# A change to a kernel

A Trainium2 kernel in raw Bass. Each change is traced through the code before it is run; then its result is given, and at the end why.

## The inputs

From the reference program:

~~~python
kernel_name = 'mk_early_fusion_d1_tok_img256_r4_e97e09'
~~~

The reference program's inputs, by name, type and shape:

~~~text
x: float32 [32, 1, 224, 224]
txt: float32 [32, 32, 64]
L0_tok_W: float32 [64, 64]
L0_tok_b: float32 [64]
L0_attn_Wq: float32 [64, 64]
L0_attn_bq: float32 [64]
L0_attn_Wk: float32 [64, 64]
L0_attn_bk: float32 [64]
L0_attn_Wv: float32 [64, 64]
L0_attn_bv: float32 [64]
L0_ffn_router_w1: float32 [64, 32]
L0_ffn_router_b1: float32 [32]
L0_ffn_router_w2: float32 [32, 6]
L0_ffn_router_b2: float32 [6]
L0_ffn_expert_w1: float32 [6, 64, 64]
L0_ffn_expert_b1: float32 [6, 64]
L0_ffn_expert_w2: float32 [6, 64, 64]
L0_ffn_expert_b2: float32 [6, 64]
L0_ffn_expert_w3: float32 [6, 64, 64]
L0_ffn_expert_b3: float32 [6, 64]
~~~

## The kernel

This version passes the check below. Parts that the changes do not touch are left out, as marked.

~~~python
from contextlib import ExitStack
import concourse.bass as bass
from concourse import mybir
F32 = mybir.dt.float32
F32R = mybir.dt.float32r
ALU = mybir.AluOpType
ACT = mybir.ActivationFunctionType
AX = mybir.AxisListType
P = 128
BATCH = 32
D = 64
IMG = 224
PATCH = 8
SIDE = IMG // PATCH
WP2 = SIDE // 4
HROW = IMG // 2
TXT = 32
NIMG = SIDE * SIDE // 2
TOK = SIDE * SIDE + TXT
HALF = TOK // 2
ROWS = 102
TT = HALF // ROWS
G = 2 * TT
NT = -(-TOK // P)
E_ = 6
RH = 32
PAIRS = E_ // 2
CHUNKS = 2 * PAIRS
EPS = 1e-5
SCALE = D ** -0.5
BIG = 3.0e38
RING = 3
LAG = dict(X=0, E=1, A=2, B=3, P=4, T=5, F=6)
DEPTH = max(LAG.values())
WORK = 5
def width(t):
    return min(P, TOK - P * t)
def score_tiles(j):
    return ((0,), (1,), (2,), (3, 4), (5,), (6,), ())[j]
def bank_users(j):
    out = []
    if j < CHUNKS:
        out += [("F", "hidden1", j)]
    out += [("B", "scores_t", j, 0), ("B", "scores_t", j, 1)]
    if j < CHUNKS:
        out += [("F", "spread", j), ("F", "hidden2", j)]
    if j == 0:
        out += [("E", "embed"), ("P", "attn", 0), ("P", "attn", 1)]
    out += [("A", "scores", t, h) for t in score_tiles(j) for h in (0, 1)]
    out += {
        0: [],
        1: [("E", "tokens"), ("T", "router", 0), ("T", "router", 1)],
        2: [("X", "patches"), ("T", "logits")],
        3: [("A", "values")],
        4: [("P", "norm2", 0), ("P", "norm2", 1), ("E", "norm1", 0), ("E", "norm1", 1)],
        5: [("E", "query", 0), ("E", "query", 1)],
        6: [("A", "shifted", 0), ("A", "shifted", 1), ("T", "weights", 0), ("T", "weights", 1),
            ("F", "back")],
    }[j]
    return out
class Use:
    def __init__(self, bank, filled, drained, step):
        self.bank, self.filled_at, self.drained_at, self.step = bank, filled, drained, step
    def filled(self):
        return self.filled_at + self.step.turn * self.step.filled_per_turn
    def drained(self):
        return self.drained_at + self.step.turn * self.step.drained_per_turn[self.bank]
    def read(self):
        return self.drained() + 1
class Step:
    def __init__(self, at, turn=0):
        self.at, self.turn = at, turn
    def runs(self, stage):
        return 0 <= self.at - LAG[stage] < BATCH
    def ring(self, stage):
        return (self.at - LAG[stage]) % RING
    def image(self, stage):
        return self.at - LAG[stage] + RING * self.turn
    def has(self, stage, back):
        return self.at - LAG[stage] - back >= 0
    def count(self, stage, each, part=None, back=0):
        b = self.at - LAG[stage] - back
        return b * each + (each if part is None else part) + self.turn * (RING * each)
    def ring_dma(self, stage, back=0):
        return 16 * ((self.at - LAG[stage] - back) // RING + 1) + self.turn * 16
FIRST_LOOPED = DEPTH + 1
TURNS = (BATCH - FIRST_LOOPED) // RING
AFTER_LOOP = FIRST_LOOPED + TURNS * RING
LAST = BATCH + DEPTH
def plan():
    uses, filled, drained = {}, 0, [0] * WORK
    in_step = [name for j in range(NT) for name in bank_users(j)]
    def walk(steps):
        nonlocal filled
        for s in steps:
            at = (s - FIRST_LOOPED) % RING * len(in_step)
            for n, (stage, *name) in enumerate(in_step):
                if Step(s).runs(stage):
                    bank = (at + n) % WORK
                    uses[s, tuple(name)] = (bank, filled + 1, drained[bank])
                    filled += 1
                    drained[bank] += 1
    walk(range(FIRST_LOOPED))
    before, were = filled, list(drained)
# ... lines 105 to 110 left out
    walk(range(AFTER_LOOP, LAST))
    return uses, per_turn, drained_per_turn
USES, FILLED_PER_TURN, DRAINED_PER_TURN = plan()
Step.filled_per_turn = FILLED_PER_TURN
Step.drained_per_turn = DRAINED_PER_TURN
def use(step, *name):
    return Use(*USES[step.at, name], step)
def last_use(step, *name):
    if step.at != AFTER_LOOP and step.at != FIRST_LOOPED:
        return Use(*USES[step.at - 1, name], step)
    turns = 1 if step.at == FIRST_LOOPED else 1 - TURNS
    at = FIRST_LOOPED + RING - 1
    bank, filled, drained = USES[at, name]
    return Use(bank, filled - turns * FILLED_PER_TURN, drained - turns * DRAINED_PER_TURN[bank], step)
for _name in (("query", 1), ("shifted", 1), ("weights", 1), ("norm2", 1), ("values",)):
    _u = last_use(Step(FIRST_LOOPED), *_name)
    assert (_u.bank, _u.filled_at, _u.drained_at) == USES[FIRST_LOOPED - 1, _name]
def run_steps(eng, body):
    for s in range(FIRST_LOOPED):
        body(Step(s))
    with eng.Fori(0, TURNS) as turn:
        for u in range(RING):
            body(Step(FIRST_LOOPED + u, turn))
    for s in range(AFTER_LOOP, LAST):
        body(Step(s))
def encoder_kernel(nc, x, txt, tok_W, tok_b, Wq, bq, Wk, bk, Wv, bv, r_w1, r_b1, r_w2, r_b2,
                   e_w1, e_b1, e_w2, e_b2, e_w3, e_b3, out):
    ctx = ExitStack()
    with ctx:
        def sb(name, shape, dt=F32):
            return ctx.enter_context(nc.sbuf_tensor(name, shape, dt))
        def sem(name):
            return ctx.enter_context(nc.semaphore(name))
        work = [ctx.enter_context(nc.psum_tensor(f"work{k}", [P, 512], F32)) for k in range(WORK)]
        ps_attn = ctx.enter_context(nc.psum_tensor("ps_attn", [P, 2, 512], F32))
        ps_moe = ctx.enter_context(nc.psum_tensor("ps_moe", [P, 512], F32))
# ... lines 147 to 155 left out
        NF = 2 * D + 2 * RH + E_ * D
        QC, VC, RC, EC = 0, D, 2 * D, 2 * D + 2 * RH
# ... lines 158 to 187 left out
        sq = {k: sb(f"sq{k}", [ROWS, G * D]) for k in (1, 2)}
        xn = {k: sb(f"xn{k}", [ROWS, G, 2 * D]) for k in (1, 2)}
        pair1 = sb("pair1", [P, RING, TOK], F32R)
        pair2 = sb("pair2", [P, RING, TOK], F32R)
        query_hi = sb("query_hi", [P, RING, TOK], F32R)
        values = sb("values", [P, RING, NT, D + 1])
        row_max = sb("row_max", [P, NT, 2])
        minus_max = sb("minus_max", [P, NT])
        max_diag = sb("max_diag", [P, TOK], F32R)
        shifted = [sb("shifted_hi", [P, RING, TOK], F32R), sb("shifted_lo", [P, RING, TOK], F32R)]
        probs = sb("probs", [P, 3, TOK])
        attn_t = sb("attn_t", [D + 1, TOK])
# ... lines 200 to 233 left out
        filled = sem("filled")
        drained = [sem(f"drained{k}") for k in range(WORK)]
        by_patch_ready = sem("by_patch_ready")
        patches_ready = sem("patches_ready")
        total_ready = {k: sem(f"total_ready{k}") for k in (1, 2)}
        norm_step = {k: sem(f"norm_step{k}") for k in (1, 2)}
        var_step = {k: sem(f"var_step{k}") for k in (1, 2)}
        hi1_ready = sem("hi1_ready")
        hi2_ready = sem("hi2_ready")
        max_ready = sem("max_ready")
        diag_ready = sem("diag_ready")
        shifted_hi = sem("shifted_hi")
# ... lines 246 to 255 left out
        EXPO_AT, GAP_AT, WEIGHTS_AT, ROUTE = 14, 17, 22, 25
        N_LOADS = 33
        N_CONSTS = 16 + E_
        N_PREP = 20
        block = ctx.enter_context(nc.Block())
        def groups(ap):
            return ap.rearrange("p (g d) -> p g d", d=D)
        def wide(stat_ap, n=D):
            return stat_ap.unsqueeze(2).broadcast_to([ROWS, G, n])
        def wait_read(eng, u):
            eng.wait_ge(drained[u.bank], u.read())
        @block.sync
        def _(sp):
            def load(dst, src):
                sp.dma_start(dst, src).then_inc(weights_loaded, 16)
# ... lines 271 to 292 left out
            def load_image(S):
                if S.has("X", RING):
                    sp.wait_ge(by_patch_ready, S.count("X", 1, back=RING))
                    sp.wait_ge(patches_ready, S.count("X", 1, back=RING))
                b = S.image("X")
                k = S.ring("X")
                rows = x[b, 0].rearrange("(r p) w -> r p w", p=PATCH)
                for h in range(2):
                    sp.dma_start(pixels[h * SIDE:(h + 1) * SIDE, k, :].rearrange("r (p w) -> r p w", p=PATCH),
                                 rows[:, :, h * HROW:(h + 1) * HROW]).then_inc(pixels_loaded[k], 16)
                sp.dma_start(text[:, k, :], txt[b].rearrange("(r p) d -> r (p d)", p=2)
                             ).then_inc(text_loaded[k], 16)
            def body(S):
                if S.runs("X"):
                    load_image(S)
                if S.runs("F"):
                    b = S.image("F")
                    k = S.ring("F")
                    wait_read(sp, use(S, "back"))
                    sp.dma_start(out[b].rearrange("(t r p) d -> r t (p d)", t=TT, r=ROWS),
                                 result[:, k, :].rearrange("r (t q) -> r t q", t=TT)
                                 ).then_inc(stored[k], 16)
# ... lines 315 to 318 left out
        def _(pool):
# ... lines 320 to 350 left out
            def norm(S, stage, k, x_ap):
                step = norm_step[k]
                total, mean = stat[k][:2]
                pool.wait_ge(total_ready[k], S.count(stage, 1))
                if S.has(stage, 1):
                    pool.wait_ge(var_step[k], S.count(stage, 2, 1, back=1))
                pool.tensor_tensor(mean[:, :], total[:, :], one_of_d[0:ROWS, :], ALU.mult).then_inc(step, 1)
                pool.wait_ge(step, S.count(stage, 5, 1))
                pool.tensor_tensor(groups(xc[k][:, :]), groups(x_ap), wide(mean[:, :]), ALU.subtract
                                   ).then_inc(step, 1)
                pool.wait_ge(step, S.count(stage, 5, 2))
                pool.tensor_tensor(sq[k][:, :], xc[k][:, :], xc[k][:, :], ALU.mult).then_inc(step, 1)
            def norm_end(S, stage, k):
                step = norm_step[k]
                _, _, _, var, rstd = stat[k]
                pool.wait_ge(var_step[k], S.count(stage, 2))
                pool.tensor_tensor(rstd[:, :], var[:, :], minus_half[0:ROWS, :], ALU.pow).then_inc(step, 1)
                pool.wait_ge(step, S.count(stage, 5, 4))
                if S.has(stage, 1):
                    pool.wait_ge({1: hi1_ready, 2: hi2_ready}[k], S.count(stage, 2, back=1))
                both = [ROWS, G, 2, D]
                pool.tensor_tensor(xn[k][:, :, :].rearrange("p g (k d) -> p g k d", k=2),
                                   groups(xc[k][:, :]).unsqueeze(2).broadcast_to(both),
                                   rstd[:, :].unsqueeze(2).unsqueeze(3).broadcast_to(both), ALU.mult
# ... lines 375 to 381 left out
                            if t == 0 and S.has("A", 1):
                                pool.wait_ge(shifted_hi, S.count("A", 2, back=1))
                            pool.tensor_tensor(max_diag[0:n, t * P:t * P + n], ident[0:n, 0:n],
                                               minus_max[0:n, t:t + 1].broadcast_to([n, n]), ALU.mult
                                               ).then_inc(diag_ready, 1)
                    if j == 0 and S.runs("P"):
                        for i in range(2):
                            wait_read(pool, use(S, "attn", i))
                        pool.tensor_tensor(h2[:, S.ring("P"), :], attn[:, :], h1[:, S.ring("P"), :],
                                           ALU.add).then_inc(h2_ready, 1)
                    if j == 1 and S.runs("P"):
                        norm(S, "P", 2, h2[:, S.ring("P"), :])
                    if j == 2:
                        if S.runs("E"):
                            norm(S, "E", 1, h1[:, S.ring("E"), :])
                        if S.runs("P"):
                            norm_end(S, "P", 2)
                    if j == 3 and S.runs("E"):
                        norm_end(S, "E", 1)
            run_steps(pool, body)
        @block.tensor
        def _(pe):
            pe.wait_ge(weights_loaded, 16 * N_LOADS)
            pe.wait_ge(consts_made, N_CONSTS)
            pe.transpose(ps_moe[:, 0:D], raw_tok[:, :], ident[0:D, 0:D])
            pe.matmul(ps_moe[0:D, P:2 * P], raw_first[:, QC:QC + D], center[:, :], start=True, stop=True)
            pe.matmul(ps_moe[0:D, 2 * P:3 * P], raw_k[:, :], center[:, :], start=True, stop=True)
            pe.matmul(ps_attn[:, 0, 0:EC], center[:, :], raw_first[:, 0:EC], start=True, stop=True)
            pe.matmul(ps_attn[:, 1, 0:NF - EC], center[:, :], raw_first[:, EC:NF], start=True, stop=True
                      ).then_inc(prep_filled, 1)
            pe.wait_ge(prep_copied, 4)
            pe.matmul(work[0][:, 0:P], query_t[:, :], key_t[:, :], start=True, stop=True
                      ).then_inc(prep_filled, 1)
            pe.wait_ge(prep_copied, N_PREP)
            def take(S, *name, after=()):
                u = use(S, *name)
                least = {u.bank: u.drained()} if u.drained_at > 0 else {}
                for v in after:
                    if v.bank != u.bank or v.drained_at + 1 > u.drained_at:
                        least[v.bank] = v.read()
                for bank, count in least.items():
                    pe.wait_ge(drained[bank], count)
                return work[u.bank]
            def two_passes(dst, w, c, n, rhs):
                pe.matmul(dst, w[0][:, c:c + n], rhs, start=True, stop=False)
                return pe.matmul(dst, w[1][:, c:c + n], rhs, start=False, stop=True)
            def attend(S, t):
                n = width(t)
                for h in range(2):
                    wait_read(pe, use(S, "scores_t", t, h))
                    if t == 0 and S.has("B", 1):
                        pe.wait_ge(attn_copied, S.count("B", 2, h + 1, back=1))
                    pe.matmul(ps_attn[0:D + 1, h, 0:HALF], values[0:n, S.ring("B"), t, :],
                              probs[0:n, t % 3, h * HALF:(h + 1) * HALF],
                              start=(t == 0), stop=(t == NT - 1)).then_inc(attended, 1)
            def experts_out(S, c):
                h, q = divmod(c, PAIRS)
                wait_read(pe, use(S, "spread", c))
                if q == 0 and (h == 1 or S.has("F", 1)):
                    pe.wait_ge(moe_copied, S.count("F", 2, h, back=0))
                pe.matmul(ps_moe[0:D, 0:HALF], w3[:, q, :], scaled[:, c % 2, :], start=(q == 0), stop=False)
                if q == PAIRS - 1:
                    pe.matmul(ps_moe[0:D, 0:HALF], b3[:, :],
                              weights_t[:, S.ring("F"), h * HALF:(h + 1) * HALF],
                              start=False, stop=True).then_inc(chunk_done, 1)
            def body(S):
                for j in range(NT):
                    h, q = divmod(j, PAIRS)
                    cols = slice(h * HALF, (h + 1) * HALF)
                    if j < CHUNKS and S.runs("F"):
                        bank = take(S, "hidden1", j)
                        two_passes(bank[:, 0:HALF], first_w, EC + q * P, P, pair2[:, S.ring("F"), cols]
                                   ).then_inc(filled, 1)
                    if S.runs("B"):
                        n, k = width(j), S.ring("B")
                        for half in range(2):
                            bank = take(S, "scores_t", j, half,
                                        after=[last_use(S, "shifted", half), last_use(S, "values")]
                                        if j == 0 else [])
                            for part in range(2):
                                mm = pe.matmul(bank[0:n, 0:HALF], pair1[:, k, j * P:j * P + n],
                                               shifted[part][:, k, half * HALF:(half + 1) * HALF],
                                               start=(part == 0), stop=(part == 1))
                            mm.then_inc(filled, 1)
                    if j >= 1 and S.runs("F"):
                        experts_out(S, j - 1)
                    if j < CHUNKS and S.runs("F"):
                        bank = take(S, "spread", j, after=[last_use(S, "weights", h)])
                        pe.matmul(bank[:, 0:HALF], pick[:, q * P:(q + 1) * P],
                                  weights_t[:, S.ring("F"), cols], start=True, stop=True
# ... lines 472 to 491 left out
                    if S.runs("A"):
                        k = S.ring("A")
                        for t in score_tiles(j):
                            n = width(t)
                            for h in range(2):
                                bank = take(S, "scores", t, h,
                                            after=[last_use(S, "query", 0), last_use(S, "query", 1)]
                                            if (t, h) == (0, 0) else [])
                                pe.matmul(bank[0:n, 0:HALF], query_hi[:, k, t * P:t * P + n],
                                          pair1[:, k, h * HALF:(h + 1) * HALF],
                                          start=True, stop=True).then_inc(filled, 1)
                    if j == 1 and S.runs("E"):
# ... lines 504 to 508 left out
                    if j == 1 and S.runs("T"):
                        k = S.ring("T")
                        for h in range(2):
                            bank = take(S, "router", h, after=[last_use(S, "norm2", h)])
                            two_passes(bank[0:2 * RH, 0:HALF], first_w, RC, 2 * RH,
                                       pair2[:, k, h * HALF:(h + 1) * HALF]).then_inc(filled, 1)
                    if j == 2 and S.runs("X"):
                        k = S.ring("X")
                        pe.wait_ge(by_patch_ready, S.count("X", 1))
                        pe.wait_ge(text_loaded[k], S.ring_dma("X"))
                        bank = take(S, "patches")
                        n = 2 * SIDE
                        pe.matmul(bank[:, 0:n], by_patch[:, 0:P], ident[0:n, 0:n], start=True, stop=True)
                        for w in range(1, WP2):
                            pe.transpose(bank[:, w * n:(w + 1) * n], by_patch[:, w * P:(w + 1) * P],
                                         ident[0:n, 0:n])
                        pe.transpose(bank[:, NIMG:HALF], text[:, k, :], ident[0:TXT // 2, 0:TXT // 2]
                                     ).then_inc(filled, 1)
                    if j == 2 and S.runs("T"):
                        bank = take(S, "logits", after=[use(S, "router", 0), use(S, "router", 1)])
                        for g in range(G):
                            mm = pe.matmul(bank[0:ROWS, g * 2 * E_:(g + 1) * 2 * E_],
                                           routed[:, g * ROWS:(g + 1) * ROWS], router2[:, :],
                                           start=True, stop=True)
                        mm.then_inc(filled, 1)
                    if j == 3 and S.runs("A"):
                        k = S.ring("A")
                        bank = take(S, "values")
                        for t in range(NT):
                            n = width(t)
                            for part in range(2):
                                mm = pe.matmul(bank[0:n, t * D:(t + 1) * D],
                                               pair1[:, k, t * P:t * P + n],
                                               first_w[part][:, VC:VC + D],
                                               start=(part == 0), stop=(part == 1))
                        mm.then_inc(filled, 1)
                    if j == 4 and S.runs("P"):
                        pe.wait_ge(norm_step[2], S.count("P", 5))
                        turn_tokens(S, "norm2", xn[2])
                    if j == 4 and S.runs("E"):
                        pe.wait_ge(norm_step[1], S.count("E", 5))
                        turn_tokens(S, "norm1", xn[1])
                    if j == 5 and S.runs("E"):
                        k = S.ring("E")
                        for h in range(2):
                            bank = take(S, "query", h, after=[use(S, "norm1", h)])
                            two_passes(bank[:, 0:HALF], score_w, 0, P, pair1[:, k, h * HALF:(h + 1) * HALF]
                                       ).then_inc(filled, 1)
                    if j == 6:
                        if S.runs("A"):
                            k = S.ring("A")
                            pe.wait_ge(diag_ready, S.count("A", NT))
                            for h in range(2):
                                cols = slice(h * HALF, (h + 1) * HALF)
                                bank = take(S, "shifted", h)
                                for part in range(2):
                                    pe.matmul(bank[:, 0:HALF], score_w[part][:, :], pair1[:, k, cols],
                                              start=(part == 0), stop=False)
                                pe.matmul(bank[:, 0:HALF], ones_r[:, :], max_diag[:, cols],
                                          start=False, stop=True).then_inc(filled, 1)
                        if S.runs("B"):
                            attend(S, NT - 1)
                        if S.runs("T"):
                            pe.wait_ge(route_step, S.count("T", ROUTE))
                            for i in range(2):
                                bank = take(S, "weights", i)
                                for g in range(G // 2):
                                    mm = pe.transpose(bank[0:4 * E_, g * ROWS:(g + 1) * ROWS],
                                                      wts_pair[:, i * (G // 2) + g, :],
                                                      ident[0:ROWS, 0:ROWS])
                                mm.then_inc(filled, 1)
                        if S.runs("F"):
                            pe.wait_ge(moe_copied, S.count("F", 2))
                            bank = take(S, "back")
                            pe.matmul(bank[0:ROWS, 0:D], moe_t[:, 0:ROWS], ident[0:D, 0:D],
                                      start=True, stop=True)
                            for g in range(1, G):
                                mm = pe.transpose(bank[0:ROWS, g * D:(g + 1) * D],
                                                  moe_t[:, g * ROWS:(g + 1) * ROWS], ident[0:D, 0:D])
                            mm.then_inc(filled, 1)
            def turn_tokens(S, name, src):
                for i in range(2):
                    bank = take(S, name, i)
                    for g in range(G // 2):
                        mm = pe.transpose(bank[:, g * ROWS:(g + 1) * ROWS], src[:, i * (G // 2) + g, :],
                                          ident[0:ROWS, 0:ROWS])
                    mm.then_inc(filled, 1)
            run_steps(pe, body)
        @block.scalar
        def _(act):
            act.wait_ge(weights_loaded, 16 * N_LOADS)
            def body(S):
                for j in range(NT):
# ... lines 602 to 614 left out
                    if S.runs("F"):
                        if j in (PAIRS, NT - 1):
                            h = 0 if j == PAIRS else 1
                            act.wait_ge(chunk_done, S.count("F", 2, h + 1))
                            act.activation(moe_t[:, h * HALF:(h + 1) * HALF], ps_moe[0:D, 0:HALF], ACT.Copy
# ... lines 620 to 624 left out
                                           bias=b2[:, j % PAIRS:j % PAIRS + 1]
                                           ).then_inc(drained[u.bank], 1)
                    if j == 4 and S.runs("T"):
                        act.wait_ge(route_step, S.count("T", ROUTE, EXPO_AT))
                        act.activation(expo[:, :, :], expo[:, :, :], ACT.Exp).then_inc(expo_ready, 1)
                    if j == 5 and S.runs("T"):
                        act.wait_ge(route_step, S.count("T", ROUTE, GAP_AT))
                        act.activation(gap_exp[:, :], gap[:, :], ACT.Exp).then_inc(gap_ready, 1)
                    if j == 0 and S.runs("E"):
                        u = use(S, "embed")
                        act.wait_ge(filled, u.filled())
                        act.activation(embed_t[:, 0:NIMG], work[u.bank][:, 0:NIMG], ACT.Identity,
                                       bias=tok_bias[:, :]).then_inc(drained[u.bank], 1)
                    if j == 1 and S.runs("E"):
                        u = use(S, "tokens")
                        act.wait_ge(filled, u.filled())
                        if S.has("E", RING):
                            act.wait_ge(h2_ready, S.count("E", 1, back=RING))
                        act.activation(h1[:, S.ring("E"), :], work[u.bank][0:ROWS, :], ACT.Copy
                                       ).then_inc(drained[u.bank], 1)
                    if j == 1 and S.runs("T"):
                        for h in range(2):
                            u = use(S, "router", h)
                            act.wait_ge(filled, u.filled())
                            act.activation(routed[:, h * HALF:(h + 1) * HALF],
                                           work[u.bank][0:2 * RH, 0:HALF], ACT.Relu
                                           ).then_inc(routed_hi, 1)
                    if j == 2:
                        if S.runs("X"):
                            u = use(S, "patches")
                            act.wait_ge(filled, u.filled())
                            act.activation(patches[:, :].rearrange("p (r h w) -> p w h r", h=2, w=WP2),
                                           work[u.bank][:, 0:NIMG].rearrange("p (w h r) -> p w h r", h=2, w=WP2),
                                           ACT.Copy).then_inc(patches_ready, 1)
                            act.activation(embed_t[:, NIMG:HALF], work[u.bank][:, NIMG:HALF], ACT.Copy
                                           ).then_inc(drained[u.bank], 1)
                    if j == 4:
                        if S.runs("P"):
                            high_half(S, "P", "norm2", pair2, hi2_ready)
                        if S.runs("E"):
                            high_half(S, "E", "norm1", pair1, hi1_ready)
                    if j == 5:
                        if S.runs("E"):
                            for h in range(2):
                                u = use(S, "query", h)
                                act.wait_ge(filled, u.filled())
                                act.activation(query_hi[:, S.ring("E"), h * HALF:(h + 1) * HALF],
                                               work[u.bank][:, 0:HALF], ACT.Copy
                                               ).then_inc(drained[u.bank], 1)
                    if j == 6:
                        if S.runs("A"):
                            for h in range(2):
                                u = use(S, "shifted", h)
                                act.wait_ge(filled, u.filled())
                                act.activation(shifted[0][:, S.ring("A"), h * HALF:(h + 1) * HALF],
                                               work[u.bank][:, 0:HALF], ACT.Copy).then_inc(shifted_hi, 1)
                        if S.runs("B"):
                            for h in range(2):
                                act.wait_ge(attended, S.count("B", 2 * NT, 2 * NT - 1 + h))
                                act.activation(attn_t[:, h * HALF:(h + 1) * HALF],
                                               ps_attn[0:D + 1, h, 0:HALF], ACT.Copy
                                               ).then_inc(attn_copied, 1)
                        if S.runs("T"):
                            for h in range(2):
                                u = use(S, "weights", h)
                                act.wait_ge(filled, u.filled())
                                act.activation(weights_t[:, S.ring("T"), h * HALF:(h + 1) * HALF],
                                               work[u.bank][0:4 * E_, 0:HALF], ACT.Copy
                                               ).then_inc(drained[u.bank], 1)
            def high_half(S, stage, name, pair, hi_ready):
                for h in range(2):
                    u = use(S, name, h)
                    act.wait_ge(filled, u.filled())
                    act.activation(pair[:, S.ring(stage), h * HALF:(h + 1) * HALF],
                                   work[u.bank][:, 0:HALF], ACT.Copy, bias=1.0 / D).then_inc(hi_ready, 1)
            run_steps(act, body)
        @block.vector
        def _(dve):
            made = 0
            def prep(instruction):
                nonlocal made
                made += 1
                instruction.then_inc(prep_copied, 1)
# ... lines 708 to 739 left out
            assert made == N_PREP
            def low_half(S, stage, name, pair, hi_ready):
                for h in range(2):
                    u = use(S, name, h)
                    cols = slice(h * HALF, (h + 1) * HALF)
                    dve.wait_ge(hi_ready, S.count(stage, 2, h + 1))
                    dve.scalar_tensor_tensor(out=pair[D:P, S.ring(stage), cols], in0=work[u.bank][D:P, 0:HALF],
                                             scalar=1.0 / D, in1=pair[D:P, S.ring(stage), cols].bitcast(F32),
                                             op0=ALU.add, op1=ALU.subtract
                                             ).then_inc(drained[u.bank], 1)
            def sum_tokens(S, stage, k, src):
                if S.has(stage, 1):
                    dve.wait_ge(norm_step[k], S.count(stage, 5, 1, back=1))
                dve.tensor_reduce(stat[k][0][:, :], groups(src), AX.X, ALU.add).then_inc(total_ready[k], 1)
            def variance(S, stage, k):
                _, _, squares, var, _ = stat[k]
                step = var_step[k]
                dve.wait_ge(norm_step[k], S.count(stage, 5, 3))
                dve.tensor_reduce(squares[:, :], groups(sq[k][:, :]), AX.X, ALU.add).then_inc(step, 1)
                dve.wait_ge(step, S.count(stage, 2, 1))
                dve.tensor_scalar(var[:, :], squares[:, :], 1.0 / D, EPS, ALU.mult, ALU.add).then_inc(step, 1)
            routed_steps = 0
            def route_from(k):
                nonlocal routed_steps
                routed_steps = k
            def step_done(S, instruction):
                nonlocal routed_steps
                routed_steps += 1
                instruction.then_inc(route_step, 1)
                dve.wait_ge(route_step, S.count("T", ROUTE, routed_steps))
            many = [ROWS, G, E_]
            def read_logits(S):
                def done(instruction):
                    step_done(S, instruction)
                route_from(0)
                u = use(S, "logits")
                dve.wait_ge(filled, u.filled())
                logits = work[u.bank][0:ROWS, 0:2 * E_ * G].rearrange("p (g e) -> p g e", e=2 * E_)
                done(dve.tensor_tensor(lg_hi[:, :, :], logits[:, :, 0:E_],
                                       router_bias[:, :].unsqueeze(1).broadcast_to(many), ALU.add))
                dve.tensor_tensor(lg[:, :, :], lg_hi[:, :, :], logits[:, :, E_:2 * E_], ALU.add
                                  ).then_inc(drained[u.bank], 1)
            def choose(S, n):
                def done(instruction):
                    step_done(S, instruction)
                left = (lg, lg_rest)[n]
                prios = prio[0:ROWS, :].unsqueeze(1).broadcast_to(many)
                if n == 0:
                    wait_read(dve, use(S, "logits"))
                    route_from(1)
                else:
                    route_from(7)
                done(dve.tensor_reduce(best[:, n, :], left[:, :, :], AX.X, ALU.max))
                done(dve.tensor_tensor(tie[:, :, :], left[:, :, :], wide(best[:, n, :], E_), ALU.is_equal))
                done(dve.tensor_tensor(tie[:, :, :], tie[:, :, :], prios, ALU.mult))
                done(dve.tensor_reduce(first_tie[:, :], tie[:, :, :], AX.X, ALU.max))
                done(dve.tensor_tensor(chosen[:, n, :, :], tie[:, :, :], wide(first_tie[:, :], E_),
                                       ALU.is_equal))
                if n == 0:
                    done(dve.scalar_tensor_tensor(out=lg_rest[:, :, :], in0=chosen[:, 0, :, :],
                                                  scalar=-BIG, in1=lg[:, :, :],
                                                  op0=ALU.mult, op1=ALU.add))
            def exponents(S):
                def done(instruction):
                    step_done(S, instruction)
                route_from(12)
                done(dve.tensor_tensor(expo[:, :, 0:E_], lg[:, :, :], wide(best[:, 0, :], E_), ALU.subtract))
                done(dve.tensor_tensor(expo[:, :, E_], best[:, 1, :], best[:, 0, :], ALU.subtract))
                assert routed_steps == EXPO_AT
            def second_gap(S):
                def done(instruction):
                    step_done(S, instruction)
                route_from(EXPO_AT)
                dve.wait_ge(expo_ready, S.count("T", 1))
                done(dve.tensor_reduce(expo_sum[:, :], expo[:, :, 0:E_], AX.X, ALU.add))
                done(dve.reciprocal(expo_inv[:, :], expo_sum[:, :]))
                done(dve.scalar_tensor_tensor(out=gap[:, :], in0=expo[:, :, E_], scalar=1.0,
                                              in1=expo_inv[:, :], op0=ALU.subtract, op1=ALU.mult))
                assert routed_steps == GAP_AT
            def weigh(S):
                def done(instruction):
                    step_done(S, instruction)
                route_from(GAP_AT)
                dve.wait_ge(gap_ready, S.count("T", 1))
                done(dve.tensor_scalar(gap[:, :], gap_exp[:, :], 1.0, None, ALU.add))
                done(dve.reciprocal(share[:, 0, :], gap[:, :]))
                done(dve.tensor_tensor(share[:, 1, :], gap_exp[:, :], share[:, 0, :], ALU.mult))
                done(dve.tensor_tensor(wsum[:, :, :, :], chosen[:, :, :, :],
                                       share[:, :, :].unsqueeze(3).broadcast_to([ROWS, 2, G, E_]), ALU.mult))
                done(dve.tensor_tensor(wts[:, :, :], wsum[:, 0, :, :], wsum[:, 1, :, :], ALU.add))
                assert routed_steps == WEIGHTS_AT
            def pair_weights(S):
                def done(instruction):
                    step_done(S, instruction)
                route_from(WEIGHTS_AT)
                done(dve.tensor_copy(wts_hi[:, :, :], wts[:, :, :]))
                both = [ROWS, G, 2, E_]
                pairs = wts_pair[:, :, :].rearrange("p g (k e) -> p g k e", k=2)
                high = wts_hi[:, :, :].bitcast(F32).unsqueeze(2).broadcast_to(both)
                done(dve.tensor_copy(pairs[:, :, :, 0:E_], high))
                done(dve.tensor_tensor(pairs[:, :, :, E_:2 * E_], wts[:, :, :].unsqueeze(2).broadcast_to(both),
                                       high, ALU.subtract))
                assert routed_steps == ROUTE
            def body(S):
                for j in range(NT):
                    if j == 1 and S.runs("X"):
                        k = S.ring("X")
                        dve.wait_ge(pixels_loaded[k], 2 * S.ring_dma("X"))
                        if S.has("X", 1):
                            dve.wait_ge(patches_ready, S.count("X", 1, back=1))
                        dve.tensor_copy(by_patch[:, :].rearrange("r (w p q) -> r p w q", p=PATCH, q=PATCH),
                                        pixels[:, k, :].rearrange("r (p w q) -> r p w q", p=PATCH, q=PATCH)
                                        ).then_inc(by_patch_ready, 1)
                    if j == 1 and S.runs("P"):
                        dve.wait_ge(h2_ready, S.count("P", 1))
                        sum_tokens(S, "P", 2, h2[:, S.ring("P"), :])
                    if j == 2 and S.runs("P"):
                        variance(S, "P", 2)
                    if j == 2 and S.runs("E"):
                        wait_read(dve, use(S, "tokens"))
                        sum_tokens(S, "E", 1, h1[:, S.ring("E"), :])
                    if j == 3 and S.runs("E"):
                        variance(S, "E", 1)
                    if S.runs("T"):
                        if j == 3:
                            choose(S, 0)
                        if j == 4:
                            exponents(S)
                        if j == 5:
                            second_gap(S)
                        if j == 6:
                            pair_weights(S)
                    if j < CHUNKS and S.runs("F"):
                        u = use(S, "spread", j)
                        dve.wait_ge(filled, u.filled())
                        wait_read(dve, use(S, "hidden2", j))
                        dve.tensor_tensor(scaled[:, j % 2, :], act2[:, j % 2, :], work[u.bank][:, 0:HALF],
                                          ALU.mult).then_inc(drained[u.bank], 1)
                    if j == 0 and S.runs("P"):
                        for i in range(2):
                            u = use(S, "attn", i)
                            gs = slice(i * (G // 2), (i + 1) * (G // 2))
                            src = work[u.bank][0:ROWS, 0:(G // 2) * (D + 1)].rearrange(
                                "p (g d) -> p g d", d=D + 1)
                            dve.wait_ge(filled, u.filled())
                            dve.reciprocal(inv_sum[:, gs], src[:, :, D]).then_inc(sums_inverted, 1)
                            dve.wait_ge(sums_inverted, S.count("P", 2, i + 1))
                            if S.has("P", 1):
                                dve.wait_ge(h2_ready, S.count("P", 1, back=1))
                            dve.tensor_tensor(groups(attn[:, :])[:, gs, :], src[:, :, 0:D],
                                              wide(inv_sum[:, :])[:, gs, :], ALU.mult
                                              ).then_inc(drained[u.bank], 1)
                    if S.runs("A"):
                        for t in score_tiles(j):
                            n = width(t)
                            for h in range(2):
                                u = use(S, "scores", t, h)
                                dve.wait_ge(filled, u.filled())
                                dve.tensor_reduce(row_max[0:n, t, h:h + 1], work[u.bank][0:n, 0:HALF],
                                                  AX.X, ALU.max).then_inc(drained[u.bank], 1)
                            for h in range(2):
                                wait_read(dve, use(S, "scores", t, h))
                            if S.has("A", 1):
                                dve.wait_ge(diag_ready, S.count("A", NT, t + 1, back=1))
                            dve.tensor_reduce(minus_max[0:n, t:t + 1], row_max[0:n, t, :], AX.X, ALU.max,
                                              negate=True).then_inc(max_ready, 1)
                    if j == 1 and S.runs("T"):
                        for h in range(2):
                            u = use(S, "router", h)
                            cols = slice(h * HALF, (h + 1) * HALF)
                            dve.wait_ge(routed_hi, S.count("T", 2, h + 1))
                            dve.scalar_tensor_tensor(out=routed[RH:2 * RH, cols],
                                                     in0=work[u.bank][RH:2 * RH, 0:HALF], scalar=0.0,
                                                     in1=routed[RH:2 * RH, cols].bitcast(F32),
                                                     op0=ALU.max, op1=ALU.subtract
                                                     ).then_inc(drained[u.bank], 1)
                    if j == 2 and S.runs("T"):
                        read_logits(S)
                    if j == 3 and S.runs("A"):
                        u = use(S, "values")
                        k = S.ring("A")
                        full = NT - 1
                        n = width(full)
                        dve.wait_ge(filled, u.filled())
                        dve.tensor_copy(values[:, k, 0:full, 0:D],
                                        work[u.bank][:, 0:full * D].rearrange("p (t d) -> p t d", d=D))
                        dve.tensor_copy(values[0:n, k, full, 0:D], work[u.bank][0:n, full * D:NT * D]
                                        ).then_inc(drained[u.bank], 1)
                    if j == 3 and S.runs("T"):
                        choose(S, 1)
                    if j == 4 and S.runs("P"):
                        low_half(S, "P", "norm2", pair2, hi2_ready)
                    if j == 4:
                        if S.runs("E"):
                            low_half(S, "E", "norm1", pair1, hi1_ready)
                    if j == 5 and S.runs("T"):
                        weigh(S)
                    if j == 6:
                        if S.runs("A"):
                            for h in range(2):
                                u = use(S, "shifted", h)
                                cols = slice(h * HALF, (h + 1) * HALF)
                                k = S.ring("A")
                                dve.wait_ge(shifted_hi, S.count("A", 2, h + 1))
                                dve.tensor_tensor(shifted[1][:, k, cols], work[u.bank][:, 0:HALF],
                                                  shifted[0][:, k, cols].bitcast(F32), ALU.subtract
                                                  ).then_inc(drained[u.bank], 1)
                        if S.runs("F"):
                            u = use(S, "back")
                            k = S.ring("F")
                            dve.wait_ge(filled, u.filled())
                            if S.has("F", RING):
                                dve.wait_ge(stored[k], S.ring_dma("F", back=RING))
                            dve.tensor_tensor(result[:, k, :], work[u.bank][0:ROWS, :], h2[:, k, :], ALU.add
                                              ).then_inc(drained[u.bank], 1)
            run_steps(dve, body)
    return nc
_INS = ["x", "txt", "L0_tok_W", "L0_tok_b", "L0_attn_Wq", "L0_attn_bq", "L0_attn_Wk", "L0_attn_bk",
        "L0_attn_Wv", "L0_attn_bv", "L0_ffn_router_w1", "L0_ffn_router_b1", "L0_ffn_router_w2",
        "L0_ffn_router_b2", "L0_ffn_expert_w1", "L0_ffn_expert_b1", "L0_ffn_expert_w2",
        "L0_ffn_expert_b2", "L0_ffn_expert_w3", "L0_ffn_expert_b3"]
def kernel(**inputs):
    import numpy as np
    import concourse.bacc as bacc
    from concourse.bass_utils import run_bass_kernel_spmd
    nc = bacc.Bacc("TRN2", target_bir_lowering=False, num_devices=1)
    arrays, args = {}, []
    for name in _INS:
        a = np.ascontiguousarray(inputs[name])
        arrays[f"in_{name}"] = a
        args.append(nc.dram_tensor(f"in_{name}", a.shape, mybir.dt.from_np(a.dtype), kind="ExternalInput").ap())
    out = nc.dram_tensor("out", (BATCH, TOK, D), F32, kind="ExternalOutput").ap()
    encoder_kernel(nc, *args, out)
    r = run_bass_kernel_spmd(nc, [arrays], core_ids=[0])
    return r.results[0]["out"]
~~~

## The check

Each version is built for the chip and then run in the instruction-level simulator with its race detector on. The run must end, and the outputs must be finite and agree with the reference within bounds. A version can fail by a data race, a semaphore race, a deadlock, NaN or inf, wrong values, a read of memory that it has not written, or a refusal by the build. The simulator fills memory that was never written with NaN and refuses most reads of bytes that still belong to an earlier tile. The race detector takes semaphore waits and drains, with what follows from them, as order. Queue order serves between TensorE's matmuls and transposes, except in the row-tile case below; on another engine it does not order a compute instruction's write after an earlier compute instruction's read, whatever the distance. It also counts as data races, when nothing orders them, two engines on one PSUM bank and 32-partition quadrant, reads included; two matmuls from different row tiles of one tiling mode into one bank and quadrant; and two Pool instructions in which different Q7 cores both read or both write the same 16 partitions, the cores being counted from each operand's start partition. A wait on an engine's compute instruction covers its earlier compute instructions. Most reads of SBUF or PSUM bytes last written under another tensor's name are refused, padding included.

## Change 1, to the kernel above

~~~diff
--- before.py
+++ after.py
@@ -36,7 +36,7 @@
 def width(t):
     return min(P, TOK - P * t)
 def score_tiles(j):
-    return ((0,), (1,), (2,), (3, 4), (5,), (6,), ())[j]
+    return ((0,), (1,), (2,), (3,), (4, 5), (6,), ())[j]
 def bank_users(j):
     out = []
     if j < CHUNKS:
@@ -52,9 +52,9 @@
         1: [("E", "tokens"), ("T", "router", 0), ("T", "router", 1)],
         2: [("X", "patches"), ("T", "logits")],
         3: [("A", "values")],
-        4: [("P", "norm2", 0), ("P", "norm2", 1), ("E", "norm1", 0), ("E", "norm1", 1)],
-        5: [("E", "query", 0), ("E", "query", 1)],
-        6: [("A", "shifted", 0), ("A", "shifted", 1), ("T", "weights", 0), ("T", "weights", 1),
+        4: [],
+        5: [("E", "norm1", 0), ("E", "norm1", 1), ("P", "norm2", 0), ("P", "norm2", 1)],
+        6: [("E", "query", 0), ("E", "query", 1), ("A", "shifted", 0), ("A", "shifted", 1), ("T", "weights", 0), ("T", "weights", 1),
             ("F", "back")],
     }[j]
     return out
@@ -542,13 +542,13 @@
                                                first_w[part][:, VC:VC + D],
                                                start=(part == 0), stop=(part == 1))
                         mm.then_inc(filled, 1)
-                    if j == 4 and S.runs("P"):
+                    if j == 5 and S.runs("E"):
+                        pe.wait_ge(norm_step[1], S.count("E", 5))
+                        turn_tokens(S, "norm1", xn[1])
+                    if j == 5 and S.runs("P"):
                         pe.wait_ge(norm_step[2], S.count("P", 5))
                         turn_tokens(S, "norm2", xn[2])
-                    if j == 4 and S.runs("E"):
-                        pe.wait_ge(norm_step[1], S.count("E", 5))
-                        turn_tokens(S, "norm1", xn[1])
-                    if j == 5 and S.runs("E"):
+                    if j == 6 and S.runs("E"):
                         k = S.ring("E")
                         for h in range(2):
                             bank = take(S, "query", h, after=[use(S, "norm1", h)])
@@ -658,12 +658,12 @@
                                            ACT.Copy).then_inc(patches_ready, 1)
                             act.activation(embed_t[:, NIMG:HALF], work[u.bank][:, NIMG:HALF], ACT.Copy
                                            ).then_inc(drained[u.bank], 1)
-                    if j == 4:
+                    if j == 5:
+                        if S.runs("E"):
+                            high_half(S, "E", "norm1", pair1, hi1_ready)
                         if S.runs("P"):
                             high_half(S, "P", "norm2", pair2, hi2_ready)
-                        if S.runs("E"):
-                            high_half(S, "E", "norm1", pair1, hi1_ready)
-                    if j == 5:
+                    if j == 6:
                         if S.runs("E"):
                             for h in range(2):
                                 u = use(S, "query", h)
@@ -853,13 +853,9 @@
                     if j == 1 and S.runs("P"):
                         dve.wait_ge(h2_ready, S.count("P", 1))
                         sum_tokens(S, "P", 2, h2[:, S.ring("P"), :])
-                    if j == 2 and S.runs("P"):
-                        variance(S, "P", 2)
                     if j == 2 and S.runs("E"):
                         wait_read(dve, use(S, "tokens"))
                         sum_tokens(S, "E", 1, h1[:, S.ring("E"), :])
-                    if j == 3 and S.runs("E"):
-                        variance(S, "E", 1)
                     if S.runs("T"):
                         if j == 3:
                             choose(S, 0)
@@ -913,6 +909,8 @@
                                                      in1=routed[RH:2 * RH, cols].bitcast(F32),
                                                      op0=ALU.max, op1=ALU.subtract
                                                      ).then_inc(drained[u.bank], 1)
+                    if j == 2 and S.runs("P"):
+                        variance(S, "P", 2)
                     if j == 2 and S.runs("T"):
                         read_logits(S)
                     if j == 3 and S.runs("A"):
@@ -927,11 +925,13 @@
                                         ).then_inc(drained[u.bank], 1)
                     if j == 3 and S.runs("T"):
                         choose(S, 1)
-                    if j == 4 and S.runs("P"):
-                        low_half(S, "P", "norm2", pair2, hi2_ready)
-                    if j == 4:
+                    if j == 3 and S.runs("E"):
+                        variance(S, "E", 1)
+                    if j == 5:
                         if S.runs("E"):
                             low_half(S, "E", "norm1", pair1, hi1_ready)
+                        if S.runs("P"):
+                            low_half(S, "P", "norm2", pair2, hi2_ready)
                     if j == 5 and S.runs("T"):
                         weigh(S)
                     if j == 6:
~~~

### Trace

1. The hunks, in order.
- `score_tiles`: tiles 0..6 are now split (0),(1),(2),(3),(4,5),(6). This touches work banks, `row_max`, `minus_max`, `diag_ready`, and shifts every later position in `bank_users`.
- `bank_users`: j=4 loses both norms; j=5 gets norm1 0/1 then norm2 0/1; j=6 gets query 0/1 in front of shifted.
- PE: `turn_tokens` moves to j=5 (norm1 first), query to j=6.
- ACT: `high_half` moves to j=5 (norm1 first), the query copies to j=6.
- DVE: `variance` for P goes after the router block at j=2, and for E to after `choose(S, 1)` at j=3.
- DVE: `low_half` moves to j=5, norm1 first, before `weigh`.

2. Positions in a step, counted from the new `bank_users`.
- j=0 holds 0..9: hidden1 0, scores_t 1,2, spread 3, hidden2 4, embed 5, attn 6,7, scores 8,9.
- j=1 holds 10..19, with router at 18,19. j=2 holds 20..28.
- j=3: hidden1 29, scores_t 30,31, spread 32, hidden2 33, scores 34,35, values 36.
- j=4: 37..45. j=5: hidden1 46, scores_t 47,48, spread 49, hidden2 50, scores 51,52, norm1 53,54, norm2 55,56.
- j=6: scores_t 57,58, query 59,60, shifted 61,62, weights 63,64, back 65.
The length is still 66, so the step base mod 5 is 0, 1, 2 over the ring of three. Positions before the change were values 38, query 57,58, shifted 61,62.

3. Does PE issue in this order? At j=5 the printed code does scores, norm1, norm2. At j=6 it does scores_t, query, shifted, weights, back. Both match the list, so `filled` counts keep their meaning in the printed part. Lines 472 to 491 and 504 to 508 are left out, but the change does not touch them.

4. Do the new places deadlock? At j=3 DVE issues `variance(S, "E", 1)`, which needs `norm_step[1]` 3 from Pool's j=2 `norm`; that in turn needs `total_ready`, raised by DVE at j=2 ahead of it. Pool's `norm_end` for E at j=3 then gives step 5, and PE waits for it at j=5. ACT at j=5 runs `gap_exp` before `high_half`, and DVE runs `second_gap` before `low_half` and `weigh` after it. The DVE wait on `hi_ready` is met by ACT after PE's norm1 fill. No cycle appears in the printed lines; Pool's lines 375 to 381 are left out.

5. Does query see a full `pair1`? `take(S, "query", h, after=[use(S, "norm1", h)])` waits for norm1 h's drain, which DVE's `low_half` raises after waiting on the high half. norm1 is at 53,54 and query at 59,60, so their banks differ by one (3,4 against 4,0). For query 0, the bank's own wait covers position 54 and `after` covers 53. That one closes.

6. `take` keeps a dictionary: `least[v.bank] = v.read()`. Two `after` uses on one bank would leave only the last. Which lists hold two?
- scores(0,0): query 0 and 1, at 59,60, banks 4 and 0 relative: distinct.
- logits: router 0 and 1, at 18,19: distinct.
- scores_t(0,half): `after=[last_use(S, "shifted", half), last_use(S, "values")]`. shifted 0 is 61, bank 1; values is 36, bank 1. They are equal. Before the change values was 38, bank 3, and distinct. shifted 1 is bank 2 and stays distinct.
So for half 0 the values count, listed second, replaces the shifted 0 count. It is smaller, because values comes before shifted in the same step.

7. Could another wait stand in for the lost one? Case one, the base grows by 66 into the next step (for example step 2 to 3). Step 3 has base residue 2, so scores_t(0,0) is on bank (2+1)%5=3. Step 2 has base residue 1; its last bank-3 position is 62, shifted 1: (1+62)%5=3. `u.drained()` therefore waits for DVE's drain of shifted 1, and a wait on an engine's compute instruction covers its earlier compute instructions. DVE's shifted 0 write is covered, and ACT's with it through `dve.wait_ge(shifted_hi, ...)`. That case closes.

8. Case two, the ring wraps: step 3 (residue 2) to step 4 (residue 0). In step 4 scores_t(0,0) has position 1 and bank 1. Step 3 runs X, E, A, B only. Its bank-1 positions satisfy (2+n)%5=1, so n=64, 59, ...; weights 1 (64) needs T, whose lag is 5, so it is absent. The last user is query 0 at 59, drained by ACT before ACT's shifted copies. Shifted 0 in step 3 is on (2+61)%5=3, and values on (2+36)%5=3. The `after` entry becomes `least[3]` = values' read count. Between them scores at 51 also drains bank 3, so the values count is reached long before shifted 0 drains.

9. Does PE meet any other wait in between? `hidden1` needs F (lag 6) and does not run at step 4. After the shifted matmuls of step 3, PE does `attend(S, NT - 1)`. That waits on scores_t(6,h) (ACT's lines 602 to 614 are left out) and, only for t==0, on `attn_copied`. Those scores_t banks, positions 57,58, are (2+57)%5=4 and 0, and neither is shifted's bank. T and F blocks are idle. Even a DVE drain of position 57 or 58 would come before shifted's, since PE fills shifted afterwards and take order bounds nothing later.

10. Are the bytes the same? Step 3 writes `shifted[0][:, S.ring("A"), ...]` and `shifted[1][:, k, cols]` with ring (3-2)%3=1. Step 4 reads `shifted[part][:, k, ...]` with ring("B") (4-3)%3=1, half 0. Same tensor, same slice. The writers are ACT and DVE, the reader PE. The Trainium skill's overview page says engines run in parallel and synchronise only through semaphores, and that unsynced concurrent access to the same memory is a real hazard. No printed wait orders this read after either write.

11. Later wraps, such as step 6 to 7: `hidden1` is on bank 0, whose last user is weights 0 (63); scores_t(0,0) on bank 1 has weights 1 (64). Both are drained by ACT after its own shifted copies, so `shifted[0]` is ordered. DVE's `shifted[1]` write is not: DVE's drain of shifted 0 is on bank 3. The hole in `shifted[1]` thus remains at every wrap, in the loop too.

12. The remaining places. Router's `after` norm2 has a single entry. The asserts on `last_use(Step(FIRST_LOOPED), ...)` compare step 6 with step 9 less one turn; both have residue 2 and all stages running, so they hold. The banks of `norm` are drained by DVE's `low_half` in the order norm1, norm2 as filled.

13. Weighing. The missing order at step 4 follows from the counts alone, on every schedule. If PE really ran ahead it would read a ring slot not yet written, so NaN or an unwritten read is possible; the unordered pair itself is the certain part. Forecast: the race detector reports a data race on `shifted` half 0 between the ACT or DVE write and PE's scores_t(0,0) read.

Verdict before the run: it fails with a data race (chance of passing: 4 in 100).

### Result

The version failed with a data race.

~~~text
RaceCondition: Single-core race (core 0)
WRITE(shifted_hi) without proper synchronization with prior op READ(shifted_hi) which is PE instruction #200, but this WRITE is only synchronized with PE instructions through #194.
Prior Instruction I-1197 :  PE Matmult wait:S[drained3]>=13 out=[dt.float32@work1_set:[[512, 128], [1, 408]]] in=[dt.float32r@shifted_hi_set+816:[[2448, 128], [1, 408]], dt.float32r@pair1_set+816:[[2448, 128], [1, 128]]] start_tensor_calc=True stop_tensor_calc=False tile_size=(128, 128) tile_position=(0, 0) 
Current Instruction I-4509 : ACT Activation wait:S[filled]>=69 out=[dt.float32r@shifted_hi_set+816:[[2448, 128], [1, 408]]] in=[dt.float32@work3_set:[[512, 128], [1, 408]], 0, 1, 0] func=ActivationFunctionType.Copy  update:S[shifted_hi]++1
~~~

## Trying a fix

Steps 6 and 8 found it: PE's `scores_t` (0,0) read of `shifted_hi` slot +816, guarded only by `drained3>=13` (values), against ACT's `filled>=69` copy from `work3`. `take` must keep the larger count per bank; mending it there protects every `after` list.

~~~diff
--- before.py
+++ after.py
@@ -417,5 +417,5 @@
                 u = use(S, *name)
                 least = {u.bank: u.drained()} if u.drained_at > 0 else {}
-                for v in after:
+                for v in sorted(after, key=lambda v: v.drained_at):
                     if v.bank != u.bank or v.drained_at + 1 > u.drained_at:
                         least[v.bank] = v.read()
~~~

Uses come in rising `drained_at`, so the last entry kept for a bank is the largest. On bank 3 that is the drain of shifted 0, which DVE raises after ACT's copy and after its own values copies. The key is a plain number, also inside the loop. The wait looks back to the step before, so no cycle is expected. The risk is a second fault from the moved norm or query blocks, perhaps resting on left-out lines. Chance of passing: 92 in 100.

The patched version passed the check.

The run confirms the cure under the simulator's race detector; the patched version was not run on a chip. The read was not guarded by `drained3>=13` alone: `take` also waited for its own bank, `work1`, but that wait covers query 0 and not ACT's copy of shifted 0. PE now waits for the drain of shifted 0, and the count for values is implied by it on the same bank. No order beyond what the `after` list asks is added, and the moved norm and query blocks stay. The forecast's feared second fault did not show.

## Why change 1 failed

A list of waits merged by bank must keep the largest count for each bank, because the smaller is implied by it and not the reverse. The rule comes from the code's arithmetic. Before the change values stood at position 38, two banks from shifted 0, so both waits survived. The Trainium skill's overview page says engines synchronise only through semaphores, so a chip could read old or unwritten operands there.

The trace in hindsight. Steps 6, 8 and 9 decided it and hold: the overwritten entry, then the ring wrap where no other wait stands in. One clause of step 1 is false: the new split does not shift every later position. By itself it moves only the scores of tile 4, values, and the `hidden1`, `scores_t`, `spread` and `hidden2` entries of j=4; shifted stays at 61, 62, as step 2 counts. In step 9, "neither is shifted's bank" holds for shifted 0 only: shifted 1 is on (2+62)%5=4, the bank of position 57. That wait counts only the drain of position 57, so it orders neither half of shifted. The verdict does not rest on it. Step 9 touched ACT's left-out lines and step 4 Pool's; neither carries the verdict. The `shifted[1]` hole of step 11 has the same cause, is not named by any run, and is closed by the same repair. The patched version's pass settles step 4's deadlock doubt for the simulator.

To carry over. When a change moves entries in a modulo bank rotation, recompute the banks of every wait list that is merged by bank. Check that two entries on one bank keep the larger count, at the ring wrap as well as between ordinary steps.
